# A change to a kernel

A Trainium2 kernel in raw Bass. Each change is traced through the code before it is run; then its result is given, and at the end why.

## The inputs

From the reference program:

~~~python
kernel_name = 'mk_seq_postln_d1_jaxref_r4_fa05a4'
~~~

The reference program's inputs, by name, type and shape:

~~~text
L0_attn_x: float32 [8, 1024, 256]
L0_attn_Wq: float32 [256, 256]
L0_attn_bq: float32 [256]
L0_attn_Wk: float32 [256, 256]
L0_attn_bk: float32 [256]
L0_attn_Wv: float32 [256, 256]
L0_attn_bv: float32 [256]
L0_attn_Wo: float32 [256, 256]
L0_attn_bo: float32 [256]
L0_ffn_router_w0: float32 [256, 32]
L0_ffn_wg0: float32 [32, 256, 128]
L0_ffn_wu0: float32 [32, 256, 128]
L0_ffn_wd0: float32 [32, 128, 256]
L0_ffn_router_w1: float32 [256, 32]
L0_ffn_wg1: float32 [32, 256, 128]
L0_ffn_wu1: float32 [32, 256, 128]
L0_ffn_wd1: float32 [32, 128, 256]
~~~

## The kernel

This version passes the check below. Parts that the changes do not touch are left out, as marked.

~~~python
import numpy as np
import concourse.bass as bass
from concourse import mybir
from contextlib import ExitStack
F32, BF16, I32, U32 = mybir.dt.float32, mybir.dt.bfloat16, mybir.dt.int32, mybir.dt.uint32
F32R = mybir.dt.float32r
ALU, ACT, AX = mybir.AluOpType, mybir.ActivationFunctionType, mybir.AxisListType
P = 128
L, D, H, DH = 1024, 256, 16, 16
DC = D // P
G = 4
HALF = 512
# ... lines 13 to 30 left out
NE, HID, NG, TOPK = 32, 128, 2, 2
# ... lines 32 to 61 left out
ROW = D + 1
# ... lines 63 to 71 left out
def home(nb):
    return nb * L - 2 * P
def region(nb):
    return P + home(nb)
def list_rows(nb):
    return NE * region(nb) + 2 * SPILL
def scatter_rows(pool, source, g, kk, index, dram):
    return pool.indirect_dma_start(dram["rows"][g], bass.IndirectOffsetOnAxis(ap=index, axis=0), source, None)
def attention_phase(nc, nb, dram, keep, cols):
    b_jobs, a_jobs = schedule(nb)
    n_steps = SPB * nb
    first = min(b_jobs)
# ... lines 84 to 87 left out
    for t in range(first, steps_end):
# ... lines 89 to 101 left out
    with ExitStack() as ctx:
        sb = lambda name, shape, dt=F32: ctx.enter_context(nc.sbuf_tensor(name + "_sb", shape, dt))
# ... lines 104 to 106 left out
        w_q, w_k, w_v, w_o = (sb(n, [P, DC, D]) for n in ("w_q", "w_k", "w_v", "w_o"))
        bias = sb("bias", [P, 3, DC])
        bo_row = sb("bo_row", [P, D])
# ... lines 110 to 128 left out
        y = sb("y", [P, KC, D])
        stage = [sb(f"stage{i}", [P, TOPK, ROW]) for i in range(2)]
# ... lines 131 to 188 left out
        def rotate(eng, b, c, which):
# ... lines 190 to 194 left out
            eng.tensor_tensor(f[:, :], f[:, :], trig[:, 0, :], ALU.mult).then_inc(s_pool, 1)
            eng.tensor_tensor(swapped[:, :], swapped[:, :], trig[:, 1, :], ALU.mult).then_inc(s_pool, 1)
            eng.wait_ge(s_pool, at + 2)
            eng.tensor_tensor(f[:, :], f[:, :], swapped[:, :], ALU.add).then_inc(s_pool, 1)
# ... lines 199 to 205 left out
        def upper(vec, b, c, which):
# ... lines 207 to 212 left out
            vec.tensor_scalar(parts[which][:, 0, :].bitcast(I32), feat[which][:, :].bitcast(I32), TOP12, None,
                              ALU.bitwise_and).then_inc(s_mask, 1)
        def norm_o(eng, b):
# ... lines 216 to 218 left out
            for c in range(DC):
                o = o_feat[b % 2][:, c, :]
                eng.tensor_tensor(o, o, o_den[:, c, :], ALU.mult).then_inc(s_pool, 1)
                eng.wait_ge(s_pool, at + 2 * c + 1)
                eng.tensor_scalar(o, o, bias[:, 2, c:c + 1], None, ALU.add).then_inc(s_pool, 1)
        def choose(pool, b):
# ... lines 225 to 232 left out
            pool.tensor_scalar(keep["weight"][:, 0, :, tile], by(denom[:, :]), 0.5, None, ALU.mult).then_inc(s_route, 1)
# ... lines 234 to 236 left out
            pool.tensor_tensor(keep["weight"][:, 1, :, tile], by(exps[:, n * NE:]),
                               keep["weight"][:, 0, :, tile], ALU.mult).then_inc(s_route, 1)
        def rank_sums(pool, b):
# ... lines 240 to 246 left out
            pool.tensor_tensor(get(totals[:, :]), get(totals[:, :]),
                              keep["count"][:, :, :].unsqueeze(3).to_broadcast([P, NG, NE, KC]), ALU.add).then_inc(s_rank, 1)
            pool.wait_ge(s_rank, at + 4)
            pool.tensor_tensor(keep["count"][:, :, :], keep["count"][:, :, :],
                              get(incl[:, :])[:, :, :, KC - 1], ALU.add).then_inc(s_rank, 1)
            pool.wait_ge(s_rank, at + 5)
            pool.tensor_tensor(rr, rr, get(totals[:, :]).rearrange("p g e t -> p g t e"), ALU.add).then_inc(s_rank, 1)
            if b == nb - 1:
# ... lines 255 to 257 left out
                pool.tensor_scalar(far, rr, float(region(nb)), None, ALU.is_ge).then_inc(s_rank, 1)
                pool.wait_ge(s_rank, at + 7)
                pool.tensor_tensor(far, far, keep["spill"][:, :, :].unsqueeze(2).to_broadcast([P, NG, KC, NE]),
                                   ALU.mult).then_inc(s_rank, 1)
                pool.wait_ge(s_rank, at + 8)
                pool.tensor_tensor(rr, rr, far, ALU.add).then_inc(s_rank, 1)
                at += 3
            pool.wait_ge(s_rank, at + 6)
            pool.tensor_tensor(ii, rr, hot[0][:, :, :, :], ALU.mult).then_inc(s_rank, 1)
            pool.wait_ge(s_rank, at + 7)
            pool.tensor_tensor(rr, rr, hot[1][:, :, :, :], ALU.mult).then_inc(s_rank, 1)
        @block.sync
        def _(sp):
# ... lines 271 to 339 left out
            def blank(i):
                g, at = divmod(i * BLANK, NE)
                rows = dram["rows"][g][0:NE * region(nb), :].rearrange("(e r) w -> r e w", e=NE)
                if i == 0:
                    sp.wait_ge(s_ones, 2 * NSTK + 4)
                if at == 0:
                    spill = dram["rows"][g][NE * region(nb):, :].rearrange("(e r) w -> r e w", e=2)
                    sp.dma_start(spill[0:P], keep["blank"][:, :].unsqueeze(1).to_broadcast([P, 2, ROW])).then_inc(s_blank, 16)
                sp.dma_start(rows[0:P, at:at + BLANK, :], keep["blank"][:, :].unsqueeze(1).to_broadcast([P, BLANK, ROW])
# ... lines 349 to 361 left out
            def stage_in(b, t):
# ... lines 363 to 366 left out
                sp.dma_start(stage[t % 2][:, :, 0:D], dram["x1"][m * P:(m + 1) * P, :].unsqueeze(1).to_broadcast([P, TOPK, D])
# ... lines 368 to 398 left out
        def _(pool):
# ... lines 400 to 412 left out
            for _, name, args in pool_order:
# ... lines 414 to 420 left out
                elif name == "bias_y":
                    b, = args
                    pool.wait_ge(s_y, 16 * (b + 1))
                    pool.tensor_tensor(y[:, :, :], y[:, :, :], bo_row[:, :].unsqueeze(1).to_broadcast([P, KC, D]),
                                       ALU.add).then_inc(s_pool, 1)
# ... lines 426 to 431 left out
                elif name == "list":
# ... lines 433 to 439 left out
                    pool.tensor_copy(rows[:, :, D:ROW].bitcast(I32), keep["place"][:, :, m:m + 1]).then_inc(s_marked, 1)
# ... lines 441 to 445 left out
        def _(act):
# ... lines 447 to 459 left out
            def values(b, i):
# ... lines 461 to 463 left out
                act.activation(v_sb[b % 2][:, i * H * VW:(i + 1) * H * VW].rearrange("p (h d) -> p h d", d=VW)[:, :, 0:DH],
                               src[:, 0:D].rearrange("p (h d) -> p h d", d=DH), ACT.Copy).then_inc(s_bdrain, 1)
# ... lines 466 to 477 left out
            for t in range(first, steps_end):
                if 0 <= t < n_steps:
                    for j in HEADS:
# ... lines 481 to 483 left out
                        act.activation(probs[t % NPR][:, j, :], src[:, :], ACT.Exp,
                                       scale=float(DH) ** -0.5).then_inc(s_bdrain, 1)
# ... lines 486 to 512 left out
        def _(pe):
# ... lines 514 to 536 left out
            def values(b, i):
                out = b_tile()
                for dc in range(DC):
                    ins = pe.matmul(out[:, 0:D], x_t[:, dc, i * P:(i + 1) * P], w_v[:, dc, :],
# ... lines 541 to 555 left out
            def project_out(b, i):
                out = a_tile()
                pe.wait_ge(s_pool, norm_o_done(b))
                for c in range(DC):
                    ins = pe.matmul(out[:, 0, 0:D], o_feat[b % 2][:, c, i * P:(i + 1) * P], w_o[:, c, :],
# ... lines 561 to 616 left out
            for t in range(first, steps_end):
# ... lines 618 to 645 left out
        def _(vec):
# ... lines 647 to 651 left out
            def add_heads(b, i):
                src = arrived()
                vec.wait_ge(s_pool, pool_no[("bias_y", (b,))] + 1)
                vec.tensor_tensor(y[:, i, :], src[:, 0, 0:D], y[:, i, :], ALU.add).then_inc(s_adrain, 1)
# ... lines 656 to 665 left out
            def split_max(u):
# ... lines 667 to 669 left out
                vec.tensor_scalar(max_parts[:, :, 0, :].bitcast(I32), maxima[u % 2][:, :, :].bitcast(I32), TOP12, None,
# ... lines 671 to 682 left out
            def norm(b):
# ... lines 684 to 695 left out
                vec.scalar_tensor_tensor(shift[:, :], mean_var[:, :, 0], -1.0, rstd[:, :], ALU.mult, ALU.mult).then_inc(s_norm, 1)
# ... lines 697 to 713 left out
            def route(b):
# ... lines 715 to 717 left out
                vec.tensor_reduce(denom[:, :], exps[:, 0:n * NE].rearrange("p (a e) -> p a e", e=NE), AX.X, ALU.add).then_inc(s_route, 1)
# ... lines 719 to 731 left out
            def ranks(b):
# ... lines 733 to 735 left out
                vec.tensor_tensor_scan(incl[:, :], con("scan"), totals[:, :], 0.0, ALU.mult, ALU.add).then_inc(s_rank, 1)
                yield 6
            def spill():
# ... lines 739 to 741 left out
                vec.scalar_tensor_tensor(move[:, :, :], keep["count"][:, :, :], float(region(nb)), number, ALU.is_gt, ALU.mult).then_inc(s_spill, 1)
                yield 1
                vec.wait_ge(s_spill, 1)
                vec.tensor_reduce(spilling[:, :], move[:, :, :], AX.X, ALU.max).then_inc(s_spill, 1)
# ... lines 746 to 750 left out
                vec.tensor_scalar(move[:, :, :], move[:, :, :], float(SPILL), float((NE + 1) * region(nb) - home(nb)), ALU.mult, ALU.add).then_inc(s_spill, 1)
                yield 1
                vec.wait_ge(s_spill, 4)
                vec.scalar_tensor_tensor(move[:, :, :], number, float(-region(nb)), move[:, :, :], ALU.mult, ALU.add).then_inc(s_spill, 1)
                yield 1
            def ranks_of_choices(b):
# ... lines 757 to 761 left out
                vec.tensor_reduce(keep["rank"][:, 0, :, half], ii, AX.X, ALU.add).then_inc(s_rank, 1)
                yield 6
                vec.tensor_reduce(keep["rank"][:, 1, :, half], rr, AX.X, ALU.add).then_inc(s_rank, 1)
# ... lines 765 to 769 left out
                vec.scalar_tensor_tensor(listed[:, :, :, half], keep["expert"][:, :, :, half], float(region(nb)),
                                         keep["rank"][:, :, :, half], ALU.mult, ALU.add).then_inc(s_rank, 1)
# ... lines 772 to 794 left out
            vec.memset(keep["count"][:, :, :], float(P)).then_inc(s_set, 1)
            for kk in range(TOPK):
                vec.tensor_scalar(keep["place"][:, kk, :], con("iota")[:, 0:nb * KC], float(TOPK * P), con("spots")[:, kk:kk + 1],
                                  ALU.mult, ALU.add).then_inc(s_set, 1)
# ... lines 799 to 805 left out
            for t in range(first, steps_end):
# ... lines 807 to 810 left out
                if 0 <= ta < n_steps:
# ... lines 812 to 814 left out
                    for k in range(2):
                        src = arrived()
                        vec.tensor_reduce(maxima[u % 2][:, 1 - k, i:i + 1], src[:, :, :].rearrange("p a q -> p (a q)"), AX.X,
                                          ALU.max).then_inc(s_adrain, 1)
                between(t)
                for name, *args in a_jobs.get(t, []):
                    if name == "O":
                        add_heads(*args)
                    elif name == "L":
                        take_logits(*args)
                    else:
                        take_counts(*args)
            for _, _, chore in sorted(chores, key=lambda x: x[0]):
                for _ in chore:
                    pass
def inverse_root(vec, s_done, at, var, rstd, half_var, scratch):
    vec.tensor_scalar(half_var[:, :], var, EPS, None, ALU.add).then_inc(s_done, 1)
    yield 1
    vec.wait_ge(s_done, at + 1)
    vec.tensor_scalar(rstd[:, :].bitcast(I32), half_var[:, :].bitcast(I32), 1, None, ALU.arith_shift_right).then_inc(s_done, 1)
    yield 1
    vec.wait_ge(s_done, at + 2)
    vec.tensor_scalar(rstd[:, :].bitcast(I32), rstd[:, :].bitcast(I32), -1.0, float(RSQRT_SEED), ALU.mult, ALU.add).then_inc(s_done, 1)
    yield 1
    for i in range(3):
        vec.wait_ge(s_done, at + 3 + 3 * i)
        vec.tensor_tensor(scratch[:, :], rstd[:, :], rstd[:, :], ALU.mult).then_inc(s_done, 1)
        yield 1
        vec.wait_ge(s_done, at + 4 + 3 * i)
        vec.scalar_tensor_tensor(scratch[:, :], scratch[:, :], -0.5, half_var[:, :], ALU.mult, ALU.mult).then_inc(s_done, 1)
        yield 1
        vec.wait_ge(s_done, at + 5 + 3 * i)
        vec.scalar_tensor_tensor(rstd[:, :], scratch[:, :], 1.5, rstd[:, :], ALU.add, ALU.mult).then_inc(s_done, 1)
        yield 1
def tables(tiles):
    cols, width = const_layout(tiles)
    out = np.zeros((P, width), np.float32)
    trig = np.zeros((P, 2, L), np.float32)
    put = lambda name, v: out.__setitem__((slice(None), slice(cols[name][0], cols[name][0] + cols[name][1])), v)
    inv_freq = (np.float32(1.0) / np.float32(10000.0) ** (np.arange(0, DH, 2, dtype=np.float32) / np.float32(DH))).astype(np.float32)
    angle = (np.arange(L, dtype=np.float32)[:, None] * inv_freq[None, :]).astype(np.float32).T
    dim = np.arange(P) // (P // DH)
    trig[:, 0] = np.cos(angle)[dim % (DH // 2)]
    trig[:, 1] = (np.sin(angle)[dim % (DH // 2)] * np.where(dim < DH // 2, np.float32(-1), np.float32(1))[:, None])
    put("ident", np.eye(P, dtype=np.float32))
    put("tri", np.triu(np.ones((P, P), np.float32), 1))
    put("iota", np.arange(cols["iota"][1], dtype=np.float32)[None, :])
    put("scan", (np.arange(NG * NE * KC) % KC != 0).astype(np.float32)[None, :])
    put("pid", np.arange(P, dtype=np.float32)[:, None])
    put("spots", (np.arange(P)[:, None] * TOPK + np.arange(TOPK)[None, :]).astype(np.float32))
    return out, trig
def host_arrays(inp, nb):
    x = np.ascontiguousarray(inp["attn_x"][:nb])
    by_dim = np.arange(D).reshape(DC, P // DH, DH).transpose(0, 2, 1).reshape(D)
    chunks = lambda w: np.ascontiguousarray(w.reshape(DC, P, -1).transpose(1, 0, 2))
    out = {
        "x_t": np.ascontiguousarray(x.transpose(0, 2, 1).reshape(nb, DC, P, L).transpose(0, 2, 1, 3)),
        "x": np.ascontiguousarray(x.reshape(nb, KC, P, D).transpose(0, 2, 1, 3)),
        "w_q": chunks(inp["attn_Wq"].T[:, by_dim]),
        "w_k": chunks(inp["attn_Wk"].T[:, by_dim]),
        "w_v": chunks(inp["attn_Wv"].T),
        "w_o": chunks(inp["attn_Wo"].T),
        "bias": np.ascontiguousarray(np.stack([inp["attn_bq"][by_dim], inp["attn_bk"][by_dim], inp["attn_bv"]])
                                     .reshape(3, DC, P).transpose(2, 0, 1)),
        "bo_row": np.ascontiguousarray(np.broadcast_to(inp["attn_bo"][None, :], (P, D))),
        "router": chunks(np.concatenate([inp["ffn_router_w0"], inp["ffn_router_w1"]], axis=1)),
    }
    out["consts"], out["trig"] = tables(n_tiles(nb * L))
    by_chunk = lambda w: w.reshape(NE, DC, P, HID).transpose(2, 0, 1, 3)
    for g in range(NG):
        out[f"w_gu{g}"] = np.ascontiguousarray(np.stack([by_chunk(inp[f"ffn_wg{g}"]), by_chunk(inp[f"ffn_wu{g}"])], axis=3))
        out[f"w_d{g}"] = np.ascontiguousarray(inp[f"ffn_wd{g}"].transpose(1, 0, 2))
    return out
def expert_phase(nc, nb, dram, keep, cols):
    tokens = nb * L
    NT = n_tiles(tokens)
# ... lines 891 to 896 stand in the diff
    OWNER_STEPS = 27
    CUT_STEPS = OWNER_STEPS + 1 + 2 * (1 + NG)
    BACK_FROM, ADD_LAG = 6, 5
    def backs_at(n):
        span = NT - BACK_FROM - ADD_LAG - 3
        part = lambda i: min(TT, max(0, i) * TT // span)
        return range(part(n - NT - BACK_FROM), part(n - NT - BACK_FROM + 1))
    with ExitStack() as ctx:
        sb = lambda name, shape, dt=F32: ctx.enter_context(nc.sbuf_tensor(name + "_sb", shape, dt))
        ps = lambda name, shape: ctx.enter_context(nc.psum_tensor(name, shape, F32))
        sem = lambda name: ctx.enter_context(nc.semaphore(name))
        consts = keep["consts"]
        con = lambda name: consts[:, cols[name][0]:cols[name][0] + cols[name][1]]
        w_gu = [sb(f"w_gu{g}", [P, NE * DC * 2 * HID]) for g in range(NG)]
        w_d = sb("w_d", [P, SLOTS * D])
        down_at = lambda g: (WE if g == 0 else 0) * D
        acc = w_gu[0][:, 0:TT * D].rearrange("p (t d) -> p t d", d=D)
        x_rows = [sb(f"x_rows{i}", [P, ROW]) for i in range(NXG)]
        x_cols = [sb(f"x_cols{i}", [P, DC, P]) for i in range(NXT)]
        gate = [sb(f"gate{i}", [P, HID]) for i in range(2)]
        hidden = [sb(f"hidden{i}", [P, HID]) for i in range(2)]
        hidden_t = [sb(f"hidden_t{i}", [P, P]) for i in range(2)]
        y_rows = [sb(f"y_rows{i}", [P, D]) for i in range(NY)]
        back = [sb(f"back{i}", [P, TOPK, ROW]) for i in range(NBK)]
        pair = TOPK * D
        last = [w[:, i * pair:(i + 1) * pair].rearrange("p (k d) -> p k d", k=TOPK)
                for w, n in ((w_gu[1], NE * DC * 2 * HID // pair), (w_d, SLOTS * D // pair)) for i in range(n)][:TT]
        NB = len(last)
        cut = lambda y, at, n: y_rows[y][:, at:at + n]
        per_expert = lambda x: x.rearrange("p (g e) -> p g e", g=NG)
        n_int, n_fl, ends, ones_ne = (per_expert(cut(0, i * NG * NE, NG * NE)) for i in range(4))
        n_int = n_int.bitcast(I32)
        below = cut(1, 0, 2 * NG * NE).rearrange("p (h g e) -> p h g e", h=2, g=NG)
        first, held, moved = (cut(1, 2 * NG * NE + 2 * NG * i, 2 * NG).rearrange("p (h g) -> p h g", h=2) for i in range(3))
        again = cut(2, 4 * NG + 4, 2 * NG).rearrange("p (h g) -> p h g", h=2)
        spare_at = cut(2, 6 * NG + 4, 2)
        ones = cut(5, 0, P)
        owner = cut(2, 0, 4 * NG).rearrange("p (w h g) -> p w h g", w=2, h=2)
        tile_id = cut(2, 4 * NG, 2).unsqueeze(2)
# ... lines 936 to 942 stand in the diff
        rstd2, half_var2, newton2, shift2 = (flat[:, (16 + 2 * i) * KC:(18 + 2 * i) * KC].rearrange("p (b t) -> p b t", b=2)
                                             for i in range(4))
        ps_x = [ps(f"ps_x{i}", [P, 2 * DC, P]) for i in range(2)]
        ps_g = [ps(f"ps_g{i}", [P, 512]) for i in range(2)]
        ps_h = ps("ps_h", [P, 512])
        ps_y = [ps(f"ps_y{i}", [P, 512]) for i in range(2)]
        ps_id = ps("ps_id", [P, 512])
        s_wgu = [[sem(f"w_gu_in{g}_{c}") for c in range(WCHUNK)] for g in range(NG)]
        s_wd = [[sem(f"w_d_in{g}_{c}") for c in range(WCHUNK)] for g in range(NG)]
        s_route = sem("routing_step")
        s_tab, s_owner = sem("owners_transposed"), sem("owners_ready")
        s_cut, s_spare, s_spot = sem("cuts_ready"), sem("spare_places"), sem("spot_made")
        s_x = [sem(f"x_rows_in{i}") for i in range(NXG)]
        s_xt, s_xc = sem("x_transposed"), sem("x_cols_made")
        s_gu, s_silu, s_hid = sem("gate_up_done"), sem("gate_made"), sem("hidden_made")
        s_ht, s_htc, s_down, s_yr = sem("hidden_transposed"), sem("hidden_t_made"), sem("down_done"), sem("y_rows_made")
        s_placed = [sem(f"y_placed{i}") for i in range(NY)]
        s_back = [sem(f"back_in{i}") for i in range(NBK)]
        s_stage, s_marked = [sem(f"stage_in{i}") for i in range(NBK)], sem("stage_marked")
        s_listed = [sem(f"stage_listed{i}") for i in range(NBK)]
        s_add = sem("row_added")
        s_last = [sem(f"last_in{i}") for i in range(NB)]
        s_half, s_both = sem("second_choice_weighted"), sem("second_choice_added")
        s_norm, s_stat = sem("norm_step"), sem("row_statistics")
        s_scales, s_fin, s_out = sem("scales_ready"), sem("normalised"), keep["s_out"]
        block = ctx.enter_context(nc.Block())
        def load_weights(sp, g, c):
            w = DC * 2 * HID
            sp.dma_start(w_gu[g][:, c * WE * w:(c + 1) * WE * w],
                         dram[f"w_gu{g}"][:, c * WE:(c + 1) * WE].rearrange("p e c s h -> p (e c s h)")).then_inc(s_wgu[g][c], 16)
        def load_down(sp, g, c):
            at = down_at(g) + c * WE * D
            sp.dma_start(w_d[:, at:at + WE * D],
                         dram[f"w_d{g}"][:, c * WE:(c + 1) * WE].rearrange("p e d -> p (e d)")).then_inc(s_wd[g][c], 16)
        def weights_at(i):
            return [i // WE] if i % WE == 0 and i < NE else []
        W0_FIRST = 2
        W0_AT = [2 * c for c in range(WCHUNK - W0_FIRST)]
        W1_AT = [40 + 8 * c for c in range(WCHUNK)]
        def placed(eng, n):
            eng.wait_ge(s_placed[n % NY], 16 * (n // NY + 1))
        def list_used(eng, m):
            eng.wait_ge(s_listed[m % NBK], 16 * TOPK * (m // NBK + 1))
        def load_stage(sp, m):
            n = (nb - 1) * KC + m % KC
            if m >= NBK:
                list_used(sp, m - NBK)
            sp.dma_start(back[m % NBK][:, :, 0:D], dram["x1"][n * P:(n + 1) * P, :].unsqueeze(1).to_broadcast([P, TOPK, D])
                         ).then_inc(s_stage[m % NBK], 16)
        def load_rows(sp, n):
            g, i = divmod(n, NT)
            if n == 0:
                for i2 in range(2):
                    sp.wait_ge(keep["s_list"][i2], 16 * LISTS * (nb - 1) * KC // 2)
            if i == 0:
                for m in range(KC - NBK, KC):
                    list_used(sp, g * KC + m)
            if n >= NXG:
                sp.wait_ge(s_xt, n - NXG + 1)
                sp.wait_ge(s_spot, n - NXG + 1)
            row = 2 * NG + (i // P) * NG + g
            at = sp.value_load(owner_row[row:row + 1, i % P:i % P + 1], min_val=0, max_val=list_rows(nb) - P)
            sp.dma_start(x_rows[n % NXG][:, :], dram["rows"][g][bass.ds(at, P), :]).then_inc(s_x[n % NXG], 16)
        def stored(eng, g):
            for i in range(NY):
                placed(eng, NT * (g + 1) - 1 - i)
        def load_last(sp, t):
            if t >= NB:
                sp.wait_ge(s_add, TOPK * TT + t - NB + 1)
            sp.dma_start(last[t % NB],
                         dram["y"][1][t * P * TOPK:(t + 1) * P * TOPK, :].rearrange("(p k) d -> p k d", k=TOPK)
                         ).then_inc(s_last[t % NB], 16)
        @block.sync
        def _(sp):
            for m in range(NBK):
                load_stage(sp, m)
            for c in range(W0_FIRST):
                load_weights(sp, 0, c)
                load_down(sp, 0, c)
            for m in range(NBK, KC):
                load_stage(sp, m)
            sp.wait_ge(s_owner, 1)
            for n in range(NXG):
                load_rows(sp, n)
            for m in range(KC, KC + NBK):
                load_stage(sp, m)
            for n in range(N):
                if n < KC - NBK:
                    load_stage(sp, KC + NBK + n)
                if n + NXG < N:
                    load_rows(sp, n + NXG)
                if n in W0_AT:
                    load_weights(sp, 0, W0_FIRST + W0_AT.index(n))
                    load_down(sp, 0, W0_FIRST + W0_AT.index(n))
                if n in W1_AT:
                    load_weights(sp, 1, W1_AT.index(n))
                if n == W1_AT[-1] + 8:
                    load_down(sp, 1, 0)
                if n == NT - NXG + 2:
                    sp.wait_ge(s_down, NT)
                    for c in range(1, WCHUNK):
                        load_down(sp, 1, c)
            stored(sp, 1)
            for t in range(TT):
                load_last(sp, t)
        @block.gpsimd
        def _(pool):
# ... lines 1050 to 1056 stand in the diff
                n = (nb - 1) * KC + t
                at = (nb - 1) % 2 * KC + t
                rows = back[m % NBK]
                pool.wait_ge(s_stage[m % NBK], 16 * (m // NBK + 1))
                pool.tensor_copy(rows[:, :, D:ROW].bitcast(I32), keep["place"][:, :, n:n + 1]).then_inc(s_marked, 1)
                pool.wait_ge(s_marked, m + 1)
                for kk in range(TOPK):
                    scatter_rows(pool, rows[:, kk, :], g, kk, keep["listed"][:, kk, g, at:at + 1], dram).then_inc(s_listed[m % NBK], 16)
            for m in range(KC):
                list_stage(m)
            for n in range(N):
                place_y(n)
                if n < KC:
                    list_stage(KC + n)
            pool.wait_ge(s_add, TOPK * TT)
            for t in range(TT):
                pool.wait_ge(s_half, t + 1)
                pool.tensor_tensor(acc[:, t, :], acc[:, t, :], last[t % NB][:, 1, :], ALU.add).then_inc(s_both, 1)
        @block.scalar
        def _(act):
            def columns(n):
                act.wait_ge(s_xt, n + 1)
                if n - NXT + 1 > 0:
                    act.wait_ge(s_gu, n - NXT + 1)
                act.activation(x_cols[n % NXT][:, :, :], ps_x[n % 2][:, 0:DC, :], ACT.Copy).then_inc(s_xc, 1)
            def load_back(t):
                if t == 0:
                    act.wait_ge(s_gu, NT)
                    stored(act, 0)
                    for m in range(NG * KC - NBK, NG * KC):
                        list_used(act, m)
                if t >= NBK:
                    act.wait_ge(s_add, TOPK * (t - NBK + 1))
                act.dma_start(acc[:, t, :], dram["x1"][t * P:(t + 1) * P, :]).then_inc(s_back[t % NBK], 16)
                act.dma_start(back[t % NBK][:, :, 0:D],
                              dram["y"][0][t * P * TOPK:(t + 1) * P * TOPK, :].rearrange("(p k) d -> p k d", k=TOPK)
                              ).then_inc(s_back[t % NBK], 16)
            for n in range(-1, N):
                if n >= 0:
                    act.wait_ge(s_gu, n + 1)
                    if n - 1 > 0:
                        act.wait_ge(s_hid, n - 1)
                    act.activation(gate[n % 2][:, :], ps_g[n % 2][:, 0:HID], ACT.Silu).then_inc(s_silu, 1)
                for m in ((0, 1) if n == -1 else (n + 2,)):
                    if m < N:
                        columns(m)
                for t in backs_at(n):
                    load_back(t)
            def weigh(t):
                act.wait_ge(s_last[t % NB], 16 * (t // NB + 1))
                act.activation(last[t % NB][:, 1, :], last[t % NB][:, 1, :], ACT.Copy,
                               scale=keep["weight"][:, 1, 1, t:t + 1]).then_inc(s_half, 1)
            def finish(b):
                act.wait_ge(s_scales, b + 1)
                for i in range(KC):
                    t = b * KC + i
                    act.activation(acc[:, t, :], acc[:, t, :], ACT.Identity, bias=shift2[:, b % 2, i:i + 1],
                                   scale=rstd2[:, b % 2, i:i + 1]).then_inc(s_fin, 1)
                act.wait_ge(s_fin, KC * (b + 1))
                act.dma_start(dram["out"][b].rearrange("(t p) d -> p t d", p=P),
                              acc[:, b * KC:(b + 1) * KC, :]).then_inc(s_out, 16)
            for b in range(nb + 1):
                if b < nb:
                    for i in range(KC):
                        weigh(b * KC + i)
                if b > 0:
                    finish(b - 1)
            act.wait_ge(s_out, 16 * nb)
        @block.tensor
        def _(pe):
            def owners():
                pe.wait_ge(s_route, OWNER_STEPS)
                pe.transpose(ps_id[0:4 * NG, 0:P], cut(2, 0, 4 * NG), con("ident")).then_inc(s_tab, 1)
            def transpose_x(n):
                pe.wait_ge(s_x[n % NXG], 16 * (n // NXG + 1))
                if n - 1 > 0:
                    pe.wait_ge(s_xc, n - 1)
                for dc in range(DC):
                    ins = pe.transpose(ps_x[n % 2][:, dc, :], x_rows[n % NXG][:, dc * P:(dc + 1) * P], con("ident"))
                ins.then_inc(s_xt, 1)
            def gate_up(n, e):
                g, i = divmod(n, NT)
                for c in weights_at(i):
                    pe.wait_ge(s_wgu[g][c], 16)
                pe.wait_ge(s_xc, n + 1)
                if n - 1 > 0:
                    pe.wait_ge(s_hid, n - 1)
                for dc in range(DC):
                    ins = pe.matmul(ps_g[n % 2][:, 0:2 * HID], x_cols[n % NXT][:, dc, :],
                                    w_gu[g][:, bass.ds(e * (DC * 2 * HID) + dc * 2 * HID, 2 * HID)],
                                    start=dc == 0, stop=dc == DC - 1)
                ins.then_inc(s_gu, 1)
            def transpose_h(n):
                pe.wait_ge(s_hid, n + 1)
                if n > 0:
                    pe.wait_ge(s_htc, n)
                pe.transpose(ps_h[:, 0:P], hidden[n % 2][:, :], con("ident")).then_inc(s_ht, 1)
            def down(n, e):
                g, i = divmod(n, NT)
                for c in weights_at(i):
                    pe.wait_ge(s_wd[g][c], 16)
                pe.wait_ge(s_htc, n + 1)
                if n - 1 > 0:
                    pe.wait_ge(s_yr, n - 1)
                pe.matmul(ps_y[n % 2][:, 0:D], hidden_t[n % 2][:, :], w_d[:, bass.ds(e * D + down_at(g), D)],
                          start=True, stop=True).then_inc(s_down, 1)
            def cuts():
                pe.wait_ge(s_owner, 1)
                pe.wait_ge(s_route, CUT_STEPS)
                for h in range(2):
                    ins = pe.matmul(ps_id[:, h * 2 * P:(h + 1) * 2 * P], ones[:, :], cut(3 + h, 0, 2 * P), start=True, stop=True)
                ins.then_inc(s_cut, 1)
            owners()
            cuts()
            expert = {}
            for n in range(N + 2):
                if n == 0:
                    transpose_x(0)
                    transpose_x(1)
                if n < N:
                    g, i = divmod(n, NT)
                    row = (i // P) * NG + g
                    expert[n] = pe.value_load(owner_row[row:row + 1, i % P:i % P + 1], min_val=0, max_val=NE - 1)
                    gate_up(n, expert[n])
                if 1 <= n <= N:
                    transpose_h(n - 1)
                if 2 <= n:
                    down(n - 2, expert.pop(n - 2))
                if n + 2 < N:
                    transpose_x(n + 2)
        @block.vector
        def _(vec):
            done = [0]
            def step(ins, chained=True):
                ins.then_inc(s_route, 1)
                done[0] += 1
                if chained:
                    vec.wait_ge(s_route, done[0])
            def owners():
                held_by = keep["count"][:, :, :]
                each = lambda x: x.unsqueeze(1).to_broadcast([P, 2, NG, NE])
                of_tile = lambda x: x.unsqueeze(3).to_broadcast([P, 2, NG, NE])
                ids = tile_id[:, :, :].to_broadcast([P, 2, NG])
                step(vec.memset(ones_ne[:, :, :], 1.0), chained=False)
                step(vec.tensor_scalar(n_int[:, :, :], held_by, float(P + 1), -1.0, ALU.max, ALU.add))
                step(vec.tensor_scalar(n_int[:, :, :], n_int[:, :, :], 7, None, ALU.arith_shift_right))
                step(vec.tensor_copy(n_fl[:, :, :], n_int[:, :, :]))
                for g in range(NG):
                    ins = vec.tensor_tensor_scan(ends[:, g, :], ones_ne[:, g, :], n_fl[:, g, :], 0.0, ALU.mult, ALU.add)
                    step(ins, chained=g == NG - 1)
                for hi in range(2):
                    step(vec.tensor_scalar(tile_id[:, hi, :], con("pid"), float(hi * P), None, ALU.add), chained=hi == 1)
                step(vec.tensor_tensor(below[:, :, :, :], each(ends[:, :, :]), of_tile(ids), ALU.is_le))
# ... lines 1210 to 1216 stand in the diff
                step(vec.tensor_tensor(below[:, :, :, :], below[:, :, :, :], each(held_by), ALU.mult))
                step(vec.tensor_reduce(held[:, :, :], below[:, :, :, :], AX.X, ALU.add))
                step(vec.tensor_tensor(below[:, :, :, :],
                                       con("iota")[:, 0:NE].unsqueeze(1).unsqueeze(1).to_broadcast([P, 2, NG, NE]),
                                       of_tile(owner[:, 0, :, :]), ALU.is_equal))
# ... lines 1222 to 1231 stand in the diff
                                              ALU.mult, ALU.add))
                step(vec.tensor_scalar(owner[:, 1, :, :], owner[:, 1, :, :], float(-P), None, ALU.add))
            owners()
            assert done[0] == OWNER_STEPS, done[0]
            vec.wait_ge(s_tab, 1)
            vec.tensor_copy(owner_row[:, :], ps_id[0:4 * NG, 0:P]).then_inc(s_owner, 1)
            def spares():
                step(vec.memset(ones[:, :], 1.0), chained=False)
                for h in range(2):
                    step(vec.tensor_scalar(spare_at[:, h:h + 1], con("pid"), float(tokens * TOPK + h * P * P), None, ALU.add), chained=False)
                    for g in range(NG):
                        step(vec.tensor_scalar(tiles_cut[h][:, g, :], con("ident"), again[:, h, g:g + 1], None, ALU.mult),
                             chained=False)
                assert done[0] == CUT_STEPS, done[0]
                vec.wait_ge(s_route, CUT_STEPS)
                for h in range(2):
                    for g in range(NG):
                        step(vec.tensor_scalar(spare[:, h, g, :], con("iota")[:, 0:P], float(P), spare_at[:, h:h + 1], ALU.mult, ALU.add),
                             chained=(h, g) == (1, NG - 1))
                vec.wait_ge(s_cut, 1)
                flat = spare[:, :, :, :].rearrange("p h g n -> p (h g n)")
                vec.scalar_tensor_tensor(flat.bitcast(I32), ps_id[:, :], con("pid"), flat, ALU.is_gt, ALU.mult).then_inc(s_spare, 1)
            spares()
            vec.wait_ge(s_spare, 1)
            def tile_work(n):
                if n < N:
                    vec.wait_ge(s_silu, n + 1)
# ... lines 1259 to 1267 stand in the diff
                if 1 <= n <= N:
                    m = n - 1
                    vec.wait_ge(s_ht, m + 1)
                    if m - 1 > 0:
                        vec.wait_ge(s_down, m - 1)
                    vec.tensor_copy(hidden_t[m % 2][:, :], ps_h[:, 0:P]).then_inc(s_htc, 1)
# ... lines 1274 to 1279 stand in the diff
                for kk in range(TOPK):
                    if kk:
                        vec.wait_ge(s_add, TOPK * t + kk)
                    vec.scalar_tensor_tensor(acc[:, t, :], back[t % NBK][:, kk, 0:D], keep["weight"][:, kk, 0, t:t + 1], acc[:, t, :],
                                             ALU.mult, ALU.add).then_inc(s_add, 1)
            for n in range(N + 2):
                tile_work(n)
                for t in backs_at(n - ADD_LAG):
                    add_first(t)
            def scales(b):
                two = b % 2
                at = (KC + 12) * b
                stats, mean_var, rstd, shift = stats2[:, two], mean_var2[:, two], rstd2[:, two], shift2[:, two]
                if b > 1:
                    vec.wait_ge(s_fin, KC * (b - 1))
                vec.wait_ge(s_stat, KC * (b + 1))
                for i in range(KC):
                    vec.bn_aggr(mean_var[:, i, :], stats[:, i, :]).then_inc(s_norm, 1)
                    yield
                vec.wait_ge(s_norm, at + KC)
                yield from inverse_root(vec, s_norm, at + KC, mean_var[:, :, 1], rstd, half_var2[:, two], newton2[:, two])
                vec.wait_ge(s_norm, at + KC + 12)
                vec.scalar_tensor_tensor(shift[:, :], mean_var[:, :, 0], -1.0, rstd[:, :], ALU.mult, ALU.mult).then_inc(s_scales, 1)
                yield
            def statistics(t):
                b, i = divmod(t, KC)
                vec.wait_ge(s_add, TOPK * TT + t + 1)
                vec.bn_stats(stats2[:, b % 2, i, :], acc[:, t, :]).then_inc(s_stat, 1)
            making = iter(())
            for t in range(TT):
                vec.wait_ge(s_both, t + 1)
                vec.scalar_tensor_tensor(acc[:, t, :], last[t % NB][:, 0, :], keep["weight"][:, 0, 1, t:t + 1], acc[:, t, :],
                                         ALU.mult, ALU.add).then_inc(s_add, 1)
                for _ in range(3):
                    next(making, None)
                if t % KC:
                    statistics(t - 1)
                if t % KC == KC - 1:
                    statistics(t)
                    for _ in making:
                        pass
                    making = scales(t // KC)
            for _ in making:
                pass
def build(nc, nb, a):
    tokens = nb * L
    cols, width = const_layout(n_tiles(tokens))
    with ExitStack() as ctx:
        sb = lambda name, shape, dt=F32: ctx.enter_context(nc.sbuf_tensor(name + "_sb", shape, dt))
        keep = {
            "rank": sb("rank", [P, TOPK, NG, 2 * KC]),
            "expert": sb("expert", [P, TOPK, NG, 2 * KC]),
            "listed": sb("listed", [P, TOPK, NG, 2 * KC], I32),
            "weight": sb("weight", [P, TOPK, NG, nb * KC]),
            "spill": sb("spill", [P, NG, NE]),
            "count": sb("count", [P, NG, NE]),
            "consts": sb("consts", [P, width]),
            "blank": sb("blank", [P, ROW]),
            "place": sb("place", [P, TOPK, nb * KC], I32),
            "s_list": [ctx.enter_context(nc.semaphore(f"rows_listed{i}")) for i in range(2)],
            "s_out": ctx.enter_context(nc.semaphore("out_written")),
        }
        dram = dict(a)
        dram["parts"] = nc.dram_tensor("parts_dram", [nb * DC, 2, NPART, P, L], F32, kind="Internal").ap()
        dram["den"] = nc.dram_tensor("den_dram", [nb, H, L], F32, kind="Internal").ap()
        dram["inv"] = nc.dram_tensor("inv_dram", [nb, H, L], F32, kind="Internal").ap()
        dram["x1"] = nc.dram_tensor("x1_dram", [tokens, D], F32, kind="Internal").ap()
        dram["rows"] = [nc.dram_tensor(f"rows_dram{g}", [list_rows(nb), ROW], F32, kind="Internal").ap() for g in range(NG)]
        dram["y"] = [nc.dram_tensor(f"y_dram{g}", [tokens * TOPK + n_tiles(tokens) * P, D], F32, kind="Internal").ap() for g in range(NG)]
        attention_phase(nc, nb, dram, keep, cols)
        expert_phase(nc, nb, dram, keep, cols)
def kernel(**inputs):
    import concourse.bacc as bacc
    from concourse.bass_utils import run_bass_kernel_spmd
    arrays = host_arrays({name[3:]: np.asarray(v) for name, v in inputs.items()}, 8)
    nb = arrays["x"].shape[0]
# ... lines 1356 to 1358 left out
    args["out"] = nc.dram_tensor("out", (nb, L, D), F32, kind="ExternalOutput").ap()
    build(nc, nb, args)
    return run_bass_kernel_spmd(nc, [arrays], core_ids=[0]).results[0]["out"]
~~~

## The check

Each version is built for the chip and then run in the instruction-level simulator with its race detector on. The run must end, and the outputs must be finite and agree with the reference within bounds. A version can fail by a data race, a semaphore race, a deadlock, NaN or inf, wrong values, a read of memory that it has not written, or a refusal by the build. The simulator fills memory that was never written with NaN and refuses most reads of bytes that still belong to an earlier tile.

## Change 1, to the kernel above

~~~diff
--- before.py
+++ after.py
@@ -891,6 +891,7 @@
     TT = nb * KC
     N = NG * NT
     NXG, NXT, NY, NBK = 8, 3, 6, 4
+    NSP = 2 * NY
     WCHUNK = 4
     WE = NE // WCHUNK
     SLOTS = NE + WE
@@ -936,7 +937,7 @@
         tiles_cut = [cut(3 + h, 0, 2 * P).rearrange("p (g n) -> p g n", g=NG) for h in range(2)]
         owner_row = sb("owner_row", [4 * NG, P], I32)
         spare = sb("spare", [P, 2, NG, P])
-        spot = [sb(f"spot{i}", [P, 1], I32) for i in range(NY)]
+        spot = [sb(f"spot{i}", [P, 1], I32) for i in range(NSP)]
         flat = x_cols[0][:, :, :].rearrange("p c q -> p (c q)")
         stats2 = flat[:, 0:2 * KC * 6].rearrange("p (b t s) -> p b t s", b=2, s=6)
         mean_var2 = flat[:, 12 * KC:16 * KC].rearrange("p (b t s) -> p b t s", b=2, s=2)
@@ -1050,7 +1051,7 @@
             def place_y(n):
                 pool.wait_ge(s_yr, n + 1)
                 pool.indirect_dma_start(dram["y"][n // NT],
-                                        bass.IndirectOffsetOnAxis(ap=spot[n % NY][:, :], axis=0),
+                                        bass.IndirectOffsetOnAxis(ap=spot[n % NSP][:, :], axis=0),
                                         y_rows[n % NY][:, :], None).then_inc(s_placed[n % NY], 16)
             def list_stage(m):
                 g, t = divmod(m, KC)
@@ -1210,7 +1211,7 @@
                 step(vec.tensor_reduce(owner[:, 0, :, :], below[:, :, :, :], AX.X, ALU.add))
                 step(vec.tensor_scalar(owner[:, 0, :, :], owner[:, 0, :, :], float(NE - 1), None, ALU.min))
                 step(vec.tensor_tensor(below[:, :, :, :], below[:, :, :, :], each(n_fl[:, :, :]), ALU.mult))
-                step(vec.tensor_reduce(first[:, :, :], below[:, :, :, :], AX.X, ALU.add))
+                step(vec.tensor_reduce(first[:, :, :], below[:, :, :, 0:NE - 1], AX.X, ALU.add))
                 step(vec.tensor_tensor(below[:, :, :, :],
                                        con("iota")[:, 0:NE].unsqueeze(1).unsqueeze(1).to_broadcast([P, 2, NG, NE]),
                                        of_tile(owner[:, 0, :, :]), ALU.is_equal))
@@ -1222,10 +1223,9 @@
                 step(vec.tensor_tensor(below[:, :, :, :], below[:, :, :, :], each(keep["spill"][:, :, :]), ALU.mult))
                 step(vec.tensor_reduce(moved[:, :, :], below[:, :, :, :], AX.X, ALU.add))
                 step(vec.tensor_tensor(first[:, :, :], ids, first[:, :, :], ALU.subtract))
-                step(vec.scalar_tensor_tensor(moved[:, :, :], first[:, :, :], float(home(nb) // P), moved[:, :, :],
-                                              ALU.is_ge, ALU.mult))
                 step(vec.tensor_scalar(first[:, :, :], first[:, :, :], float(P), float(2 * P), ALU.mult, ALU.add))
                 step(vec.tensor_tensor(held[:, :, :], first[:, :, :], held[:, :, :], ALU.min))
+                step(vec.scalar_tensor_tensor(moved[:, :, :], held[:, :, :], float(region(nb)), moved[:, :, :], ALU.is_gt, ALU.mult))
                 step(vec.tensor_tensor(again[:, :, :], first[:, :, :], held[:, :, :], ALU.subtract))
                 step(vec.tensor_tensor(first[:, :, :], held[:, :, :], moved[:, :, :], ALU.add))
                 step(vec.scalar_tensor_tensor(owner[:, 1, :, :], owner[:, 0, :, :], float(region(nb)), first[:, :, :],
@@ -1259,9 +1259,9 @@
                     if n - 1 > 0:
                         vec.wait_ge(s_ht, n - 1)
                     g, i = divmod(n, NT)
-                    if n >= NY:
-                        placed(vec, n - NY)
-                    vec.tensor_tensor(spot[n % NY][:, :], x_rows[n % NXG][:, D:ROW].bitcast(I32),
+                    if n >= NSP:
+                        placed(vec, n - NSP)
+                    vec.tensor_tensor(spot[n % NSP][:, :], x_rows[n % NXG][:, D:ROW].bitcast(I32),
                                       spare[:, i // P, g, i % P:i % P + 1].bitcast(I32), ALU.max).then_inc(s_spot, 1)
                     vec.tensor_tensor(hidden[n % 2][:, :], gate[n % 2][:, :], ps_g[n % 2][:, HID:2 * HID],
                                       ALU.mult).then_inc(s_hid, 1)
@@ -1274,6 +1274,8 @@
                 if 2 <= n:
                     m = n - 2
                     vec.wait_ge(s_down, m + 1)
+                    if m >= NY:
+                        placed(vec, m - NY)
                     vec.tensor_copy(y_rows[m % NY][:, :], ps_y[m % 2][:, 0:D]).then_inc(s_yr, 1)
             def add_first(t):
                 vec.wait_ge(s_back[t % NBK], 16 * 2 * (t // NBK + 1))
~~~

### Trace

1. The diff, hunk by hunk.
- Hunk 1: adds `NSP = 2 * NY` = 12.
- Hunk 2: `spot` grows from 6 to 12 tiles of [P, 1] int32.
- Hunk 3: `place_y` indexes by `spot[n % NSP]`; `y_rows[n % NY]` and `s_placed[n % NY]` stay.
- Hunk 4: the reduce into `first` covers experts 0 to 30 of `below`, not 0 to 31.
- Hunk 5: the gate on `moved` moves two steps down and tests `held > region(nb)`.
- Hunk 6: the `spot` write waits on `placed(vec, n - NSP)`.
- Hunk 7: the `y_rows` copy gains `placed(vec, m - NY)`.

2. Constants. nb = 8, home = 8192 − 256 = 7936, region = 8064 = 63·128, home // P = 62. `n_tiles` and `SPILL` are left out. Six more 4-byte tiles are a small growth. Hunk 5 removes one `step` and adds one, so `done[0] == OWNER_STEPS` still counts 27. Both forms are chained, so the new step sees `held` through `vec.wait_ge(s_route, done[0])`, and `first = held + moved` follows it two chained steps later.

3. Slot reuse of `spot`. Can VectorE overwrite a slot while a scatter reads it? Write n goes to slot n % 12. For n = 0 to 11 the slots are fresh. At n = 12 the wait is `placed(vec, 0)`: `s_placed[0] >= 16`, the scatter that read `spot[0]`. At n = 50 the slot is 2, last read by scatter 38; `placed(vec, 38)` is `s_placed[2] >= 16·7`, and 38 is the seventh scatter on that semaphore (2, 8, …, 38). The wait names exactly the earlier reader.

4. Can a later scatter meet that wait early? `s_placed[2]` also counts scatter 44. Scatter 44 waits on `s_yr >= 45`, and that copy (m = 44) sits behind `placed(vec, 38)` from hunk 7. So one scatter per semaphore is in flight, and the wait at n = 50 repeats a value VectorE already waited for in `tile_work(46)`. An already passed value cannot be met by a different increment.

5. Write of `spot` before its read. `place_y(n)` waits only on `s_yr >= n + 1`. The chain: `load_rows` and VectorE aside, the `spot` write in `tile_work(n)` precedes the `hidden` op of tile n on the VectorE queue, which the Trainium skill, PSUM — Partial Sum Buffer, states is strict FIFO. Then `s_hid` → `transpose_h` → `s_ht` → `s_htc` → `down` → `s_down` → copy → `s_yr`. Several VectorE ops intervene before the `s_yr` increment, and the change keeps this distance at two trips.

6. Slot reuse of `y_rows`. The removed `placed(vec, n - NY)` also guarded these tiles. Copy m writes slot m % 6, last read by scatter m − 6. m = 6: `s_placed[0] >= 16`. m = N − 1: scatter N − 7, same slot. Hunk 7 closes each. For m = 0 to 5 the wait is skipped, and the slots hold routing scratch, which `owners`, `cuts` and `spares` finish before `vec.wait_ge(s_spare, 1)`. Deadlock? Scatter m − 6 needs `s_yr >= m − 5`, raised six trips earlier on the same queue, and the `list_stage` calls between scatters wait on `s_stage`, fed by SP without reference to later `s_yr` values than those trips allow. The new waits are later in program order than the old one for the same scatter (trip m + 2 against trip m), so they only loosen the graph.

7. Hunk 4, tiles inside the used range. `below` is (ends ≤ id)·n_fl. For id < ends[31] the entry of expert 31 is 0, so dropping it leaves `first` unchanged. The operand is a strided SBUF read in the free dimension, legal for `tensor_reduce`.

8. Hunk 4, surplus tiles, id ≥ ends[31]. Owner is clamped to 31. Old: local index j = id − ends[31], counted from 0 again, so the tile re-read expert 31's early rows with cut `again` = 0 while j·128 + 256 ≤ count, and wrote their places twice. New: j = id − ends[30] ≥ n_fl[31]. With count c, n_fl = (max(c, 129) − 1) >> 7, so (n_fl + 1)·128 ≥ c. The first surplus tile has `first` = (n_fl + 2)·128, `held` = c, `again` ≥ 128. Example c = 640: n_fl = 4, j = 4, first = 768, again = 128. The tile loads rows c − 128 to c, all written by the blank or by scatters, since `count` starts at P.

9. Do those tiles land in spare rows? `ps_id > pid` with again ≥ 128 holds on all 128 partitions, so `spare` is nonzero everywhere: tokens·TOPK + h·P·P + pid + col·128, that is 16384 + i·128 + pid for tile i. That is above every place (at most 16383), so the `max` picks it, and it lies within `tokens * TOPK + n_tiles * P` for i < NT. Rows are distinct per tile. No surplus tile now writes a real row. The last real tile with c = 600: n_fl = 4, j = 3, first = 640, again = 40, rows 472 to 599, first 40 partitions sent to spare, as before. `again` up to about 256·128 passes through the fp32 matmul with `ones`; only the comparison with pid < 128 uses it.

10. Hunk 5. Old gate: j ≥ 62. New gate: min(128j + 256, c) > 8064. For j = 61, first = 8064, not greater; for j = 62, first = 8192, so the gate holds when c > 8064. A real tile j = 62 needs n_fl ≥ 63, so c ≥ 8065: the gates agree on real tiles. For surplus tiles j can now exceed 62 with small c (expert 31, many surplus ids), and the new gate stays shut because `held` = c ≤ 8064. The address is then 31·8064 + c − 128, inside `list_rows(nb) - P`. The spill path needs nearly all 8192 tokens on one expert; some lines of `spill` are left out, and the gate keeps that term at zero for spread routing. `moved` is read in place at the same addresses, after its reduce wrote it.

11. Weight waits. `weights_at(i)` relies on owner ≤ i, and `owner[:, 0]` is untouched. Ids above NT − 1 in the 256-entry table are computed but not loaded.

12. Weighing. No step found a fault. The riskiest new access is the `y_rows` copy after the earlier wait moved to distance 12, closed by `placed(vec, m - NY)`; next is the surplus-tile address, held in written rows by the `min` with `held` and the new gate. The forecast is that the version passes.

Verdict before the run: it passes the check (chance of passing: 88 in 100).

### Result

The version passed the check. It also gave the right result on a Trainium2 chip.

## Why change 1 passed

A near version failed with a data race:

~~~text
RaceCondition: Single-core race (core 0)
WRITE(y_dram0) without proper synchronization with prior op WRITE(y_dram0) that updates y_placed2 to 384, but this WRITE only waited on y_placed2 >= 368. Both are SDMA packets (numbered per (queue, engine) ring, over the whole run, in the order their producers registered them): prior is packet #396 on SWDGE queue 0 (qPoolDynamic) engine 0; current is packet #400 on SWDGE queue 0 (qPoolDynamic) engine 0: same ring (engine 0), but no packet from #396 up to (not including) #400 carries DMB or WB, and a bit on the later packet itself orders nothing before it. Remedy: DMB or WB on the earlier packe [cut]
[cut]
~~~

From that version to this one:

~~~diff
--- before.py
+++ after.py
@@ -1212,5 +1212,5 @@
                 step(vec.tensor_scalar(owner[:, 0, :, :], owner[:, 0, :, :], float(NE - 1), None, ALU.min))
                 step(vec.tensor_tensor(below[:, :, :, :], below[:, :, :, :], each(n_fl[:, :, :]), ALU.mult))
-                step(vec.tensor_reduce(first[:, :, :], below[:, :, :, :], AX.X, ALU.add))
+                step(vec.tensor_reduce(first[:, :, :], below[:, :, :, 0:NE - 1], AX.X, ALU.add))
                 step(vec.tensor_tensor(below[:, :, :, :],
                                        con("iota")[:, 0:NE].unsqueeze(1).unsqueeze(1).to_broadcast([P, 2, NG, NE]),
@@ -1224,8 +1224,7 @@
                 step(vec.tensor_reduce(moved[:, :, :], below[:, :, :, :], AX.X, ALU.add))
                 step(vec.tensor_tensor(first[:, :, :], ids, first[:, :, :], ALU.subtract))
-                step(vec.scalar_tensor_tensor(moved[:, :, :], first[:, :, :], float(home(nb) // P), moved[:, :, :],
-                                              ALU.is_ge, ALU.mult))
                 step(vec.tensor_scalar(first[:, :, :], first[:, :, :], float(P), float(2 * P), ALU.mult, ALU.add))
                 step(vec.tensor_tensor(held[:, :, :], first[:, :, :], held[:, :, :], ALU.min))
+                step(vec.scalar_tensor_tensor(moved[:, :, :], held[:, :, :], float(region(nb)), moved[:, :, :], ALU.is_gt, ALU.mult))
                 step(vec.tensor_tensor(again[:, :, :], first[:, :, :], held[:, :, :], ALU.subtract))
                 step(vec.tensor_tensor(first[:, :, :], held[:, :, :], moved[:, :, :], ALU.add))
~~~

The danger was two scatters writing the same `dram["y"][0]` rows. The Trainium skill, DMA: Bandwidth & Descriptors, states that a shared ring does not order two writes and only the completion semaphore does. The message agrees, but it offers barrier bits, which that page leaves to the descriptor generators.

With the reduce over all of `below`, a surplus tile restarts at index 0 of expert 31, re-reads its rows and scatters to the same places, `n_fl[31]` tiles after the real tile. The original kernel had that line too. There the copy feeding scatter n, in `tile_work(n + 2)`, followed `placed(vec, n - NY)` of that trip, so scatters up to n − 4 had landed. The moved wait, `placed(vec, m - NY)`, covers only n − 6.

In the message, 384 = 16·24 on `y_placed2` is scatter 140, and 368 is scatter 134. The later writer lies in 141 to 145, likely 144 (packets #396 and #400).

`below[:, :, :, 0:NE - 1]` keeps the surplus index at `n_fl[31]` or above. Then `again` ≥ 128, and every partition goes to the tile's own spare rows, 16384 + i·128 + pid. Whether the duplicate writes, likely of equal values, harm a chip was not run.

The trace in hindsight. Steps 8 and 9 decided it: `again` ≥ 128 for surplus tiles, hence "No surplus tile now writes a real row". The trace did not tie this to the moved wait. Step 6 read the later waits only for slot reuse and deadlock and missed that the ordered distance between scatters grew from 4 to 6. Step 12 ranked the `y_rows` copy first, while the near run shows the duplicate `y_dram0` write as the live risk. Step 8's written rows and step 10's spill and surplus count rested partly on left-out lines (`n_tiles`, `SPILL`, `spill`). The run settles step 5's `spot` ordering for the race detector. No printed run shows a spilling input.

To carry over. When a wait on an indirect scatter's semaphore moves later, recount how far apart two scatters may now be in flight. Then check whether any two within that distance, padding tiles included, can name the same DRAM row.
